# A change to a kernel

A Trainium2 kernel in raw Bass. Each change is traced through the code before it is run; then its result is given, and at the end why.

## The inputs

From the reference program:

~~~python
kernel_name = 'mk_gnn_preln_d2_gnn_r8_2fd842'
~~~

The reference program's inputs, by name, type and shape:

~~~text
x: float32 [6250, 128]
src: int32 [200000]
dst: int32 [200000]
edge_attr_128: float32 [200000, 128]
edge_weight: float32 [200000]
L0_gnn_W: float32 [128, 128]
L0_gnn_a: float32 [1, 256]
L1_gnn_W1: float32 [3, 128, 128]
L1_gnn_b1: float32 [3, 128]
L1_gnn_g_mlp: float32 [3, 128]
L1_gnn_be_mlp: float32 [3, 128]
L1_gnn_W2: float32 [3, 128, 128]
L1_gnn_b2: float32 [3, 128]
L1_gnn_g_out: float32 [3, 128]
L1_gnn_be_out: float32 [3, 128]
~~~

## The kernel

This version passes the check below. Parts that the changes do not touch are left out, as marked.

~~~python
from contextlib import ExitStack
import concourse.bass as bass
from concourse import mybir
ALU = mybir.AluOpType
ACT = mybir.ActivationFunctionType
AX = mybir.AxisListType
# ... lines 7 to 12 stand in the diff
NODES = 6250
EDGES = 200000
LAYERS = 3
BLOCKS = -(-NODES // P)
LAST = NODES - (BLOCKS - 1) * P
COLS = BLOCKS * P
CHUNK = 512
CHUNKS = -(-COLS // CHUNK)
BY_CHUNK = CHUNK // P
TAIL_BLOCKS = 3
SETTLE = 9
PART_LEAD = 2
ELU_AT = 5
TAIL_FROM = BLOCKS - TAIL_BLOCKS
# ... lines 27 to 32 stand in the diff
BY_BANK = CHUNK // ROW
FILLS = -(-BLOCKS // BY_BANK)
# ... lines 35 to 60 left out
G_TILES = 7
G_CHUNKS = BLOCKS // G_TILES
G_HALVES = 2 * G_CHUNKS
BUCKETS = 36
BANK = (0, 1, 2, 3, 4, 0, 1, 5, 2, 3, 0, 1, 4, 5)
HOT = (0, 1, 2, 3, 0, 1, 2)
BANKS, HOTS = max(BANK) + 1, max(HOT) + 1
def since(places):
# ... lines 69 to 77 stand in the diff
WINDOW_AT = 2
LOAD_AT = 6
# ... lines 80 to 82 left out
BY_UNIT = G_CHUNKS
G_UNITS = G_HALVES // BY_UNIT
# ... lines 85 to 87 left out
UNITS = WHOLE_UNITS + 1
# ... lines 89 to 92 left out
U_WINDOW = 64
OTHERS = GROUPS - BUCKETS
FAR_LOADED = 16 * (6 + 1 + REST_U + 2 + T - 1 - TAIL_T)
STEP = 1
# ... lines 97 to 109 left out
def build(nc, x, src, dst, edge_attr, edge_weight, W, a, W1, b1, g_mlp, be_mlp, W2, b2, g_out, be_out, out):
    ctx = ExitStack()
    with ctx:
        def sb(name, shape, dt=F32):
            return ctx.enter_context(nc.sbuf_tensor(name, shape, dt))
        def sem(name):
            return ctx.enter_context(nc.semaphore(name))
        att_rows = nc.dram_tensor("att_rows", (ATT_ROWS, PARTS * ROW), BF16).ap()
# ... lines 118 to 121 left out
        gin_rows = [nc.dram_tensor(f"gin_rows{n}", (NODES, D), F32).ap() for n in range(LAYERS)]
# ... lines 123 to 129 left out
        nodes = sb("nodes", [P, BLOCKS, D])
# ... lines 131 to 140 left out
        ident = sb("ident", [P, P])
# ... lines 142 to 145 left out
        lane_one = sb("lane_one", [P, 1])
# ... lines 147 to 152 left out
        stat = sb("stat", [P, 7, BLOCKS])
        ln = sb("ln", [P, BLOCKS, 6])
        ln_mv = sb("ln_mv", [P, BLOCKS, 2])
# ... lines 156 to 176 left out
        def placed(name, shape, dt, at):
            size = (2 if dt == BF16 else 4)
            for n in shape[1:]:
                size *= n
            end = at + -(-size // 32) * 32
            assert OVER <= at and end <= TOP, (name, at, end)
            return nc.alloc_sbuf_tensor_at(name, shape, dt, offset=at), end
        SORTED_AT = TOP - 42528
        low, at = placed("low", [P, 2, BLOCKS * GROUPS], F32, SORTED_AT)
        abuf, at = placed("abuf", [P, 2, HALF_T, D], F32, at)
        ridx, at = placed("ridx", [P, GROUPS, T], I32, at)
        att, at = placed("att", [P, BLOCKS, ROW], F32, SORTED_AT)
        unit_dst, at = placed("unit_dst", [P, UNITS, U], F32, at)
        far_by_group, at = placed("far_by_group", [P, OTHERS, T], F32, at)
        assert at <= TOP - 6368
        row_part = ridx[:, :, :].bitcast(F32)
        fld, at = placed("fld", [P, FIELDS, GROUPS, T], BF16, OVER)
        iota_b, at = placed("iota_b", [P, BLOCKS, T], BF16, at)
        hi_bf, at = placed("hi_bf", [P, GROUPS, T], BF16, at)
# ... lines 196 to 198 left out
        src_i, at = placed("src_i", [P, GROUPS, T], I32, SORT_AT)
        dst_i, at = placed("dst_i", [P, GROUPS, T], I32, at)
        wgt, at = placed("wgt", [P, GROUPS, T], F32, at)
        part_i, LAST_AT = placed("part_i", [P, GROUPS, T], I32, at)
        last_part, at = placed("last_part", [P, BLOCKS, ROW], BF16, LAST_AT)
        assert at <= SORTED_AT, (at, SORTED_AT, nc.sbuf_base)
        blk_hot = []
        at = SORT_AT
# ... lines 207 to 209 left out
        scan, at = placed("scan", [P, BLOCKS, OH_T], BF16, at)
        keep_mask, at = placed("keep_mask", [P, BLOCKS, OH_T], BF16, at)
        first_hot, at = placed("pos_hot0", [P, T, P], BF16, at)
        assert at <= LAST_AT, (at, LAST_AT)
        second_hot, at = placed("pos_hot1", [P, T, P], BF16, WORK_AT)
        pos_hot = (first_hot, second_hot)
        second_field, at = placed("field1", [P, FIELDS * BLOCKS, T], BF16, at)
        field = (sums[:, COLUMNS:COLUMNS + FIELDS * BLOCKS * T // 2].bitcast(BF16).rearrange("p (f t) -> p f t", t=T), second_field)
        stage, at = placed("stage", [P, 2, P], F32, at)
# ... lines 219 to 223 left out
        turned_hot, at = placed("turned_hot", [P, 2, GROUPS * P], BF16, OVER)
        val, at = placed("val", [P, A_SLOTS, A_TILES, SUM], F32, at)
        src_hot, at = placed("src_hot", [P, A_SLOTS, A_TILES, P], F32, at)
        h_win, at = placed("h_win", [P, GROUPS, PARTS * ROW], BF16, at)
        z, at = placed("z", [P, 3, A_SLOTS, A_TILES], F32, at)
        lx, at = placed("lx", [P, STEP, ROW], F32, at)
        ly, at = placed("ly", [P, STEP, ROW], F32, at)
        lhot, at = placed("lhot", [P, STEP, P], F32, at)
        lidx, at = placed("lidx", [P, 4, STEP], I32, at)
        lsm, at = placed("lsm", [P, 5, STEP], F32, at)
        own, at = placed("own", [P, TAIL_BLOCKS, D], F32, at)
        elu, at = placed("elu", [P, TAIL_BLOCKS, D], F32, at)
        places, at = placed("places", [P, GROUPS + 1], F32, at)
        list_f, at = placed("list_f", [1, GROUPS + 1], F32, at)
# ... lines 238 to 252 stand in the diff
        attr = sums[:, 0:COLS].rearrange("p (b d) -> p b d", d=D)
        left_over = sums[:, 0:COLUMNS].rearrange("p (g t) -> p g t", t=T)
        two_parts = agg0[:, 0:BLOCKS * ROW].bitcast(BF16).rearrange("p (b t c) -> p b t c", t=2, c=ROW)
        low_lo, low_w = low[:, 0, :], low[:, 1, :]
        ps = ctx.enter_context(nc.psum_tensor("ps", [P, 8, CHUNK], F32))
# ... lines 258 to 263 left out
        s_var, s_std, s_scaled = sem("variance_ready"), sem("deviation_ready"), sem("scale_ready")
        s_normed = [sem(f"normed{n}") for n in range(2)]
        s_turned, s_copied = sem("turned"), sem("turned_copied")
        TURNS = {t: k * CHUNKS for k, t in enumerate(["att_in", "gin_in"] + [f"gin_out{n}" for n in range(LAYERS)])}
# ... lines 268 to 279 left out
        s_thot, s_given, s_zl, s_ez, s_e = sem("turned_hot_ready"), sem("rows_given"), sem("leaky_ready"), sem("exp_ready"), sem("e_ready")
        s_shot, s_val, s_added, s_kept = sem("src_hot_ready"), sem("val_ready"), sem("val_summed"), sem("block_kept")
# ... lines 282 to 290 stand in the diff
        s_ug, s_ua = [sem(f"unit_gathered{k}") for k in range(2)], [sem(f"unit_attr_loaded{k}") for k in range(2)]
        s_uraw, s_umsg, s_uhot, s_usum, s_uagg = sem("unit_raw_ready"), sem("unit_message_ready"), sem("unit_hot_ready"), sem("unit_used"), sem("unit_added")
        s_lg = [{t: sem(f"gleft_{t}{n}") for t in ("loaded", "gathered", "raw", "msg", "hot", "win", "added", "done")} for n in range(LAYERS)]
        s_left_added = sem("left_messages_added")
        s_mm, s_mmk, s_mmv = sem("product"), sem("product_kept"), sem("product_kept_by_dve")
        s_bnv, s_bns, s_bnp, s_act = sem("bn_var"), sem("bn_std"), sem("bn_scale"), sem("normed_kept")
        s_out = sem("own_rows_loaded_then_out_stored")
# ... lines 298 to 301 left out
        def rows_of(t, c):
# ... lines 303 to 308 stand in the diff
            return [(b, LAST if b == BLOCKS - 1 else P) for b in range(4 * c, min(4 * c + 4, BLOCKS))]
        def chunks_before(n, m):
            return (2 * n + m) * CHUNKS
        def kept_by_dve(m, c):
            return m == 1 and c % 3 != 1
        def wait_kept(eng, n, m, c):
# ... lines 315 to 317 left out
            eng.wait_ge(s_mmv if by_dve else s_mmk, count)
        PIECES = ((0, 13), (13, 25), (25, 37), (37, BLOCKS))
        LEFT_READY, LAST_READY = (1, 2, 4, 6), (3, 5, 7, 8)
        ALL_ROWS = 16 * (2 * len(PIECES) + 1)
        def left_of(n):
            begin, end = PIECES[n]
# ... lines 324 to 341 left out
        def normed(eng, c):
            if c % 2 == 0:
                eng.wait_ge(s_normed[1], c // 2 + 1)
            else:
                eng.wait_ge(s_normed[0], CHUNKS + c // 2 + 1)
# ... lines 347 to 355 left out
        def of_place(n, g, k, whole, rest):
            p = half_place(k)
            of_layer = whole * len(range(p, UNITS, 2)) + (rest - whole if (UNITS - 1) % 2 == p else 0)
            last = rest if isinstance(g, int) and unit(g, k) == UNITS - 1 else whole
# ... lines 360 to 366 left out
        def window_at(reg):
# ... lines 368 to 379 stand in the diff
            sp.dma_start(nodes[0:LAST, BLOCKS - 1, :], x[whole:NODES]).then_inc(s_nodes, 16)
# ... lines 381 to 419 left out
            rows = att_rows[0:COLS].rearrange("(b p) c -> p b c", p=P)
            sp.dma_start(att_rows[COLS:ATT_ROWS], zeros[:, 0:PARTS * ROW // 2].bitcast(BF16)).then_inc(s_att_row, 16)
            def store_first(n):
                begin, end = PIECES[n]
# ... lines 424 to 466 left out
            def load_left(columns, done, freed):
                most = listed(rounds_i, slice(0, 1), GROUPS + 1)
                with sp.Fori(0, most) as j:
                    g, steps = listed(group_i, bass.ds(j, 1), GROUPS), listed(steps_i, bass.ds(j, 1), STEPS)
                    with sp.Fori(0, steps) as s:
                        sp.wait_ge(freed, STEPS * j + s + 1)
                        with nc.allow_non_contiguous_dma(reason="one edge to a partition"):
                            for to, of in columns:
                                sp.dma_start(to, of[:, bass.ds(g * T + s * STEP, STEP)]).then_inc(done, 16)
            load_left(((lidx[:, 0, :], left_src), (lidx[:, 1, :], left_dst), (lsm[:, 0, :], left_w), (lsm[:, 1, :], left_u)),
# ... lines 477 to 490 stand in the diff
                             slots[at, :, c * G_TILES * D:(c + 1) * G_TILES * D].rearrange("o p e -> (o p) e")).then_inc(s_attr[c], 16)
            def load_unit(n, i, k):
                sp.wait_ge(s_usum, n * UNITS + unit(i, k) - 1 + 2)
                u = unit(i, k)
                if isinstance(i, int) and u == UNITS - 1:
# ... lines 496 to 498 left out
                else:
                    of = edge_attr[UNITS_AT:REST_AT].rearrange("(u p k) d -> u p (k d)", p=P, k=U)
                    of = of[slice(u, u + 1) if isinstance(u, int) else bass.ds(u, 1)]
                    sp.dma_start(unit_attr[:, half_place(k), :, :].rearrange("p k d -> p (k d)"), of.rearrange("o p e -> (o p) e")).then_inc(s_ua[half_place(k)], 16)
            def load_group(n, i):
                for h in range(G_HALVES):
                    if h % 2 == 0:
                        load_chunk(n, i, h // 2)
                    if h % BY_UNIT == LOAD_AT and unit_at(i, h) is not None:
# ... lines 508 to 516 stand in the diff
                load_group(n, BUCKETS - 1)
                load_left(((gidx[:, 0, :], left_src), (gidx[:, 1, :], left_dst), (gidx[:, 2, :], left_eid), (gsm[:, 0, :], left_v)),
# ... lines 519 to 528 stand in the diff
            pool.memset(ident[:, :], 1.0)
            pool.memset(tri[:, :], 1.0).then_inc(s_const, 1)
            pool.wait_ge(s_const, 1)
            pool.affine_select(out=ident[:, :], in_=ident[:, :], compare_op=ALU.is_equal, fill=0.0,
# ... lines 533 to 548 left out
            for k in range(3):
                first = P - 2 * BLOCKS if k == 0 else 0
# ... lines 551 to 571 left out
            def gather_left(gathers, ready, each, done):
                most = listed(rounds_i, slice(0, 1), GROUPS + 1)
                with pool.Fori(0, most) as j:
                    steps = listed(steps_i, bass.ds(j, 1), STEPS)
                    with pool.Fori(0, steps) as s:
                        pool.wait_ge(ready, 16 * each * (STEPS * j + s + 1))
                        pool.sem_inc(s_pool, 1)
                        for k in range(STEP):
                            for to, of, idx in gathers:
                                pool.indirect_dma_start(out=to[:, k, :], out_offset=None, in_=of,
                                                        in_offset=bass.IndirectOffsetOnAxis(ap=idx[:, k:k + 1], axis=0)).then_inc(done, 16)
# ... lines 583 to 587 left out
            pool.wait_ge(s_kept, LEFT_AT + 2)
# ... lines 589 to 600 stand in the diff
                            gather_left(((gx, gin_rows[n], gidx[:, 0, :]), (gy, edge_attr, gidx[:, 2, :])), s_lg[n]["loaded"], 4, s_lg[n]["gathered"])
                        u = unit(i, k)
                        pool.wait_ge(s_uraw, n * UNITS + u - 1 + 2)
                        for t in range(tiles_of(i, k)):
                            half = G_HALVES * i + BY_UNIT * k + t - GATHER_LEAD
                            pool.wait_ge(s_used, G_HALVES * (n * BUCKETS + 1) + half)
                            pool.indirect_dma_start(out=unit_x[:, half_place(k), t, :], out_offset=None, in_=gin_rows[n],
                                                    in_offset=bass.IndirectOffsetOnAxis(ap=unit_src[:, u, t:t + 1], axis=0)).then_inc(s_ug[half_place(k)], 16)
        @block.scalar
        def _(act):
            act.wait_ge(s_w_turned, 1)
            act.activation(W_turned[:, :], ps[:, 7, 0:D], ACT.Copy).then_inc(s_w_kept, 1)
            act.wait_ge(s_w_turned, 2)
            act.activation(W_sb[:, D:ROW], ps[:, 7, 0:2], ACT.Copy).then_inc(s_w_kept, 1)
# ... lines 615 to 737 left out
            for c in range(A_CHUNKS):
                weigh(BLOCKS - 1, c, False)
                if c == ELU_AT:
                    settle(BLOCKS - 1 - LEFT_AT, False)
                    act.dma_start(own[:, :, :], h_rows[TAIL_FROM * P:COLS, 0:D].rearrange("(b p) c -> p b c", p=P)).then_inc(s_out, 16)
            act.wait_ge(s_elu, TAIL_FROM + 2)
            act.activation(elu[:, :, :], sums_of(TAIL_FROM, BLOCKS)[:, :, 0:D], ACT.Exp).then_inc(s_expm, 1)
            act.wait_ge(s_var, 2)
            act.activation(stat[:, 4, :], stat[:, 3, :], ACT.Sqrt).then_inc(s_std, 1)
# ... lines 747 to 753 stand in the diff
                w = width(c)
# ... lines 755 to 781 stand in the diff
                    act.activation(attr[:, first:first + tiles, :], attr[:, first:first + tiles, :], ACT.Relu).then_inc(s_msg, 1)
                def message_of_unit(i, k):
                    tiles = tiles_of(i, k)
                    act.wait_ge(s_uraw, n * UNITS + unit(i, k) + 1 + 2)
                    act.activation(unit_attr[:, half_place(k), 0:tiles, :], unit_attr[:, half_place(k), 0:tiles, :], ACT.Relu).then_inc(s_umsg, 1)
                def left_message():
                    with act.Fori(0, listed(rounds_i, slice(0, 1), GROUPS + 1)) as j:
# ... lines 789 to 807 stand in the diff
                group_of(BUCKETS - 1)
                def keep(m, c):
                    to, w = (flat, agg)[m], width(c)
                    act.wait_ge(s_mm, chunks_before(n, m) + c + 1)
                    act.activation(to[:, c * CHUNK:c * CHUNK + w], ps[:, 4 + c % 4, 0:w], ACT.Identity,
                                   bias=par[:, 3 * m, n:n + 1]).then_inc(s_mmk, 1)
                def normalise(m, c):
                    to, w = (flat, agg)[m], width(c)
# ... lines 816 to 821 stand in the diff
                    act.wait_ge(s_bnv, 2 * n + m + 1)
                    act.activation(bn_t[:, 1:2], bn_t[:, 0:1], ACT.Sqrt).then_inc(s_bns, 1)
                    act.wait_ge(s_bnp, 2 * n + m + 1)
                    for c in range(CHUNKS):
# ... lines 826 to 835 stand in the diff
            def link(ins):
                steps[0] += 1
                ins.then_inc(s_step, 1)
                vec.wait_ge(s_step, steps[0])
            def moments(begin):
                for b in range(begin, BLOCKS):
                    ins = vec.bn_stats(ln[:, b, :], nodes[:, b, :])
# ... lines 843 to 846 left out
                vec.tensor_scalar(stat[:, 3, :], ln_mv[:, :, 1], LN_EPS, None, ALU.add).then_inc(s_var, 1)
            vec.memset(zeros[:, :], 0.0)
            vec.memset(nodes[96:P, BLOCKS - 1, :], 0.0).then_inc(s_pad, 1)
# ... lines 850 to 904 left out
            def leave(n):
                begin, end = PIECES[n]
# ... lines 907 to 910 left out
            def last_of(n):
                begin, end = PIECES[n]
# ... lines 913 to 1006 left out
            def settle(p, c):
# ... lines 1008 to 1010 left out
                rows, total = sums[:, at], sums[:, slice(p * SUM + D, p * SUM + SUM) if isinstance(p, int) else bass.ds(p * SUM + D, 1)]
                node = nodes[:, slice(p, p + 1) if isinstance(p, int) else bass.ds(p, 1), :].rearrange("p o d -> p (o d)")
                done = SETTLE * p
# ... lines 1014 to 1099 left out
            vec.sem_inc(s_la["done"], 1)
            vec.wait_ge(s_list, 1)
            with vec.Fori(0, listed(rounds_i, slice(0, 1), GROUPS + 1)) as j:
                windows = listed(windows_i, bass.ds(j, 1), BLOCKS)
                with vec.Fori(0, listed(steps_i, bass.ds(j, 1), STEPS)) as s:
# ... lines 1105 to 1115 left out
                    with vec.Fori(0, windows) as w:
# ... lines 1117 to 1120 left out
                        part = sums[:, bass.ds(w * SUM, SUM)]
                        vec.tensor_tensor(part, part, ps[:, 7, 0:SUM], ALU.add).then_inc(s_la["added"], 1)
                        vec.wait_ge(s_la["added"], BLOCKS * q + w + 1)
                    vec.sem_inc(s_la["done"], 1)
# ... lines 1125 to 1131 left out
            rows = sums_of(TAIL_FROM, BLOCKS)
# ... lines 1133 to 1147 left out
            link(vec.tensor_tensor(nodes[:, of, :], nodes[:, of, :], elu[:, :, :], ALU.add))
# ... lines 1149 to 1151 left out
            link(vec.reciprocal(stat[:, 5, :], stat[:, 4, :]))
            vec.scalar_tensor_tensor(stat[:, 6, :], ln_mv[:, :, 0], -1.0, stat[:, 5, :], ALU.mult, ALU.mult).then_inc(s_scaled, 1)
            vec.memset(agg[:, NODES:AGG_COLS], 0.0)
# ... lines 1155 to 1164 stand in the diff
            vec.sem_inc(s_agg, 1)
            vec.sem_inc(s_uraw, 2)
            vec.sem_inc(s_uagg, 1)
            vec.sem_inc(s_used, G_HALVES)
# ... lines 1169 to 1187 stand in the diff
                    vec.wait_ge(s_used, halves_before + G_HALVES * g + 2 * c + 2 - 2 * HOT_SINCE[c] + G_HALVES)
                    vec.tensor_tensor(dst_hot[:, HOT[c], :, :], iota_one[:, :].unsqueeze(1).to_broadcast([P, G_TILES, P]),
                                      dl.rearrange("p o b -> p (o b)").unsqueeze(2).to_broadcast([P, G_TILES, P]), ALU.is_equal).then_inc(s_dhot, 1)
                def add_attributes(i, h):
                    first, tiles = half_of(h)
                    if h % 2 == 0:
                        vec.wait_ge(s_attr[h // 2], 16 * (n * BUCKETS + i + 1))
                    vec.wait_ge(s_gath, halves_before + G_HALVES * i + h + 1 + G_HALVES)
                    vec.tensor_tensor(attr[:, first:first + tiles, :], ps[:, BANK[h], 0:tiles * D].rearrange("p (b d) -> p b d", d=D),
                                      attr[:, first:first + tiles, :], ALU.add).then_inc(s_pre, 1)
                def add_window(g):
                    vec.wait_ge(s_used, halves_before + G_HALVES * (g + 1) + G_HALVES)
                    base = vec.value_load(base_i[0:1, slice(g, g + 1) if isinstance(g, int) else bass.ds(g, 1)], min_val=0, max_val=NODES - 1)
                    part = agg[:, bass.ds(window_at(base), WINDOW)]
                    vec.tensor_tensor(part, part, ps[:, 7, 0:WINDOW], ALU.add).then_inc(s_agg, 1)
                def add_unit(i, k):
                    u, tiles = unit(i, k), tiles_of(i, k)
# ... lines 1205 to 1212 left out
                def add_unit_window(i, k):
# ... lines 1214 to 1217 left out
                    part = agg[:, bass.ds(window_at(base), U_WINDOW)]
                    vec.tensor_tensor(part, part, ps[:, 6, 0:U_WINDOW], ALU.add).then_inc(s_uagg, 1)
                def add_left():
                    with vec.Fori(0, listed(rounds_i, slice(0, 1), GROUPS + 1)) as j:
                        windows = listed(windows_i, bass.ds(j, 1), BLOCKS)
                        with vec.Fori(0, listed(steps_i, bass.ds(j, 1), STEPS)) as s:
# ... lines 1224 to 1228 left out
                            with vec.Fori(0, windows) as w:
# ... lines 1230 to 1234 left out
                                part = agg[:, bass.ds(w * P, P)]
                                vec.tensor_tensor(part, part, ps[:, 6, 0:P], ALU.add).then_inc(s_lg[n]["added"], 1)
                                vec.wait_ge(s_lg[n]["added"], BLOCKS * q + w + 1)
                            vec.sem_inc(s_lg[n]["done"], 1)
                    vec.sem_inc(s_left_added, 1)
                def group_of(i, more, first=False):
                    last = isinstance(i, int) and i == BUCKETS - 1
                    for h in range(G_HALVES):
                        c = h // 2
                        if last and h == LAST_LEFT:
                            add_left()
                        if h % 2 == 0:
# ... lines 1247 to 1254 stand in the diff
                                turn_sources(i + 1, c + TURN_LEAD - G_HALVES // 2)
                        k = unit_at(i, h)
                        if h == WINDOW_AT and not first:
                            add_window(i - 1)
                        if h == BY_UNIT + KEEP_AT and unit_at(i, 0) is not None:
                            add_unit_window(i, 0)
                        if h == KEEP_AT and not (isinstance(i, int) and (i == 0 or unit_at(i - 1, BY_UNIT) is None)):
# ... lines 1262 to 1271 stand in the diff
                    group_of(i, True)
                group_of(BUCKETS - 1, False)
                add_window(BUCKETS - 1)
                add_unit_window(BUCKETS - 1, 1)
                def keep(m, c):
                    to, w = (flat, agg)[m], width(c)
                    vec.wait_ge(s_mm, chunks_before(n, m) + c + 1)
                    vec.tensor_scalar(to[:, c * CHUNK:c * CHUNK + w], ps[:, 4 + c % 4, 0:w], par[:, 3 * m, n:n + 1], None,
                                      ALU.add).then_inc(s_mmv, 1)
                for m in range(2):
# ... lines 1282 to 1284 left out
                    for c in range(CHUNKS):
# ... lines 1286 to 1289 left out
                        ins = vec.bn_stats(bn[:, c, :], to[:, c * CHUNK:c * CHUNK + w])
# ... lines 1291 to 1293 left out
                    vec.wait_ge(s_bns, 2 * n + m + 1)
                    link(vec.reciprocal(bn_t[:, 2:3], bn_t[:, 1:2]))
# ... lines 1296 to 1318 stand in the diff
            pe.wait_ge(s_const, 2)
            pe.wait_ge(s_attw, 32)
            pe.transpose(ps[:, 7, 0:D], W_sb[:, 0:D], ident[:, :]).then_inc(s_w_turned, 1)
# ... lines 1322 to 1326 left out
            for b in range(BLOCKS):
                c = b // BY_BANK
                pe.wait_ge(s_copied, b // BY_CHUNK + 1)
# ... lines 1330 to 1418 left out
            def sum_left(ready, hot_ready, done, product):
                with pe.Fori(0, listed(rounds_i, slice(0, 1), GROUPS + 1)) as j:
                    windows = listed(windows_i, bass.ds(j, 1), BLOCKS)
                    with pe.Fori(0, listed(steps_i, bass.ds(j, 1), STEPS)) as s:
                        q = STEPS * j + s
                        with pe.Fori(0, windows) as w:
                            pe.wait_ge(ready, q + 1)
                            pe.wait_ge(hot_ready, BLOCKS * q + w + 1)
                            for k in range(STEP):
                                ins = product(k)
                            ins.then_inc(done, 1)
            pe.wait_ge(s_list, 1)
            sum_left(s_la["val"], s_la["hot"], s_la["win"],
                     lambda k: pe.matmul(ps[:, 7, 0:SUM], lhot[:, k, :], lx[:, k, 0:SUM], start=(k == 0), stop=(k == STEP - 1)))
# ... lines 1433 to 1439 stand in the diff
            pe.sem_inc(s_usum, 2)
            for n in range(LAYERS):
                pe.wait_ge(s_copied, TURNS["gin_in" if n == 0 else f"gin_out{n - 1}"] + CHUNKS)
                halves_before, units_before = n * BUCKETS * G_HALVES, n * UNITS
                def gather(i, h):
                    first, tiles = half_of(h)
                    if h % 2 == 0:
                        pe.wait_ge(s_sturned, (halves_before + G_HALVES * i + h) // 2 + 1 if isinstance(i, int)
# ... lines 1448 to 1459 stand in the diff
                    c = h // 2
                    pe.wait_ge(s_msg, halves_before + G_HALVES * i + h + 1)
                    if h % 2 == 0:
                        pe.wait_ge(s_dhot, halves_before // 2 + G_HALVES // 2 * i + c + 1)
# ... lines 1464 to 1470 left out
                def sum_unit(i, k):
                    u, tiles = unit(i, k), tiles_of(i, k)
# ... lines 1473 to 1482 left out
                def group_of(i, more):
                    last = isinstance(i, int) and i == BUCKETS - 1
                    for h in range(G_HALVES):
                        if last and h == LAST_LEFT:
                            sum_left_messages()
                        if h + G_LEAD < G_HALVES:
                            gather(i, h + G_LEAD)
                        elif more:
                            gather(i + 1, h + G_LEAD - G_HALVES)
                        sum_half(i, h)
                        if h % BY_UNIT == SUM_AT and unit_at(i, h) is not None:
                            if last and unit_at(i, h) == 1:
                                pe.wait_ge(s_left_added, n + 1)
                            sum_unit(i, unit_at(i, h))
                for h in range(G_LEAD):
                    gather(0, h)
                group_of(0, True)
                group_of(1, True)
                with pe.Fori(2, BUCKETS - 1) as i:
                    group_of(i, True)
# ... lines 1503 to 1509 stand in the diff
                        w = width(c)
                        if m == 1:
                            pe.wait_ge(s_act, chunks_before(n, 0) + c + 1)
                        if c >= 4:
                            wait_kept(pe, n, m, c - 4)
# ... lines 1515 to 1521 stand in the diff
    import numpy as _np
# ... lines 1523 to 1535 left out
~~~

## The check

Each version is built for the chip and then run in the instruction-level simulator with its race detector on. The run must end, and the outputs must be finite and agree with the reference within bounds. A version can fail by a data race, a semaphore race, a deadlock, NaN or inf, wrong values, a read of memory that it has not written, or a refusal by the build. The simulator fills memory that was never written with NaN and refuses most reads of bytes that still belong to an earlier tile.

## Change 1, to the kernel above

~~~diff
--- before.py
+++ after.py
@@ -7,6 +7,7 @@
 F32 = mybir.dt.float32
 I32 = mybir.dt.int32
 BF16 = mybir.dt.bfloat16
+F32R = mybir.dt.float32r
 RED = bass.bass_isa.ReduceOp
 P = 128
 D = 128
@@ -27,6 +28,7 @@
 OWN_LOADS = BLOCKS - TAIL_BLOCKS + 1
 WINDOW = 128
 PARTS = 3
+HALVES = 2
 ROW = D + 2
 SUM = D + 1
 S1, S2 = D, D + 1
@@ -69,9 +71,10 @@
     n = len(places)
     return [next(d for d in range(1, n + 1) if places[(k - d) % n] == places[k]) for k in range(n)]
 BANK_SINCE, HOT_SINCE = since(BANK), since(HOT)
+STAGES = 7
 G_LEAD = 3
 FIRST = 4
-TURN_LEAD = 3
+TURN_LEAD = min(HOT_SINCE)
 ADD_AT = 3
 SUM_AT = 4
 KEEP_AT = 0
@@ -238,15 +241,18 @@
         assert at <= SORTED_AT, (at, SORTED_AT, nc.sbuf_base)
         agg, at = placed("agg", [P, AGG_COLS], F32, OVER)
         flat, at = placed("flat", [P, COLS], F32, at)
-        x_parts, end = placed("x_parts", [P, PARTS, BLOCKS, D], BF16, at)
+        x_high, end = placed("x_high", [P, BLOCKS, D], F32R, at - 4 * COLS)
+        x_low, end = placed("x_low", [P, BLOCKS, D], F32R, at)
         dst_hot, at = placed("dst_hot", [P, HOTS, G_TILES, P], F32, end)
-        src_turned, at = placed("src_turned", [P, BLOCKS * P], BF16, at)
+        src_rows, at = placed("src_rows", [P, BLOCKS * P], BF16, at)
+        src_turned, at = placed("src_turned", [P, HOTS, G_TILES * P], F32R, at)
+        x_stage, _ = placed("x_stage", [P, STAGES, CHUNK], F32, at)
         unit_x, at = placed("unit_x", [P, 2, U, D], F32, at)
         unit_attr, at = placed("unit_attr", [P, 2, U, D], F32, at)
         unit_hot, at = placed("unit_hot", [P, 2, U, U_WINDOW], F32, at)
-        ghot, at = placed("ghot", [P, STEP, P], F32, at)
-        gx, at = placed("gx", [P, STEP, D], F32, at)
-        gy, at = placed("gy", [P, STEP, D], F32, at)
+        of_moments, of_stat = ln[:, :, :].rearrange("p b s -> p (b s)"), stat[:, :, :].rearrange("p k b -> p (k b)")
+        gx, gy = (of_moments[:, k * D:(k + STEP) * D].rearrange("p (s d) -> p s d", d=D) for k in range(2))
+        ghot = of_stat[:, 0:STEP * P].rearrange("p (s d) -> p s d", d=P)
         gidx, at = placed("gidx", [P, 3, STEP], I32, at)
         gsm, at = placed("gsm", [P, 2, STEP], F32, at)
         work = sums[:, 0:COLS]
@@ -282,9 +288,9 @@
         s_z = sem("z_ready")
         s_elu, s_expm, s_settled = sem("elu_in_ready"), sem("elu_exp_ready"), sem("block_settled")
         s_la = {t: sem(f"left_{t}") for t in ("loaded", "gathered", "z", "zl", "ez", "e", "val", "hot", "win", "added", "done", "masked")}
-        s_gin_row = sem("gin_rows_stored")
+        s_gin_row = [sem(f"gin_rows_stored{k}") for k in range(2)]
         s_lo, s_attr = s_win[0:G_CHUNKS], [sem(f"slot_attr_loaded{c}") for c in range(G_CHUNKS)]
-        s_part, s_rest, s_last = sem("part_ready"), sem("rest_ready"), sem("last_part_ready")
+        s_high, s_low = sem("high_part_ready"), sem("low_part_ready")
         s_sturned, s_gath, s_pre, s_msg, s_dhot = sem("src_turned_ready"), sem("rows_gathered"), sem("message_summed"), sem("message_ready"), sem("dst_hot_ready")
         s_used, s_agg = sem("message_used"), sem("window_added")
         s_far = sem("units_loaded_then_far_edges_stored")
@@ -303,6 +309,17 @@
             if c == CHUNKS - 1:
                 return t[0:LAST, c * CHUNK:c * CHUNK + D]
             return t[:, c * CHUNK:(c + 1) * CHUNK].rearrange("p (b d) -> p b d", d=D)
+        def staged(c):
+            if c == CHUNKS - 1:
+                return x_stage[0:LAST, c % STAGES, 0:D]
+            return x_stage[:, c % STAGES, :].rearrange("p (b d) -> p b d", d=D)
+        def part_of(t, c):
+            return t[0:LAST, BLOCKS - 1, :] if c == CHUNKS - 1 else t[:, BY_CHUNK * c:BY_CHUNK * (c + 1), :]
+        def rows_stored(n, c):
+            return 16 * (n * len(range(c % 2, CHUNKS, 2)) + c // 2 + 1)
+        def all_stored(eng, n):
+            for c in (CHUNKS - 2, CHUNKS - 1):
+                eng.wait_ge(s_gin_row[c % 2], rows_stored(n, c))
         def width(c):
             return min(CHUNK, NODES - c * CHUNK)
         def blocks_of(c):
@@ -368,12 +385,18 @@
             return nc.s_assert_within(reg, 0, NODES - 1, skip_runtime_bounds_check_because="a window begins at a destination")
         @block.sync
         def _(sp):
-            def store_rows(to, ready, done):
+            def store_rows(n, of, ready):
                 for c in range(CHUNKS):
                     ready(c)
-                    rows = to[c * CHUNK:min((c + 1) * CHUNK, NODES)]
-                    sp.dma_start(rows if c == CHUNKS - 1 else rows.rearrange("(b p) d -> p b d", p=P),
-                                 rows_of(flat, c)).then_inc(done, 16)
+                    if c >= 2:
+                        sp.wait_ge(s_gin_row[c % 2], rows_stored(n, c - 2))
+                    rows = gin_rows[n][c * CHUNK:min((c + 1) * CHUNK, NODES)]
+                    sp.dma_start(rows if c == CHUNKS - 1 else rows.rearrange("(b p) d -> p b d", p=P), of(c)).then_inc(s_gin_row[c % 2], 16)
+            def store_out(ready):
+                for c in range(CHUNKS):
+                    ready(c)
+                    rows = out[c * CHUNK:min((c + 1) * CHUNK, NODES)]
+                    sp.dma_start(rows if c == CHUNKS - 1 else rows.rearrange("(b p) d -> p b d", p=P), rows_of(flat, c)).then_inc(s_out, 16)
             sp.wait_ge(s_pad, 1)
             whole = (BLOCKS - 1) * P
             sp.dma_start(nodes[:, 0:BLOCKS - 1, :], x[0:whole].rearrange("(b p) d -> p b d", p=P)).then_inc(s_nodes, 16)
@@ -477,14 +500,15 @@
                       s_la["loaded"], s_la["done"])
             for k in range(LOADS_THEN, len(loads)):
                 load_half(k)
-            store_rows(gin_rows[0], lambda c: normed(sp, c), s_gin_row)
+            store_rows(0, lambda c: rows_of(work, c), lambda c: normed(sp, c))
             slots = attr_table[0:TRASH].rearrange("(g p b) d -> g p (b d)", p=P, b=BLOCKS)
             sources = rows_by_group.rearrange("g b s -> g (b s)")
             def load_chunk(n, g, c):
                 at = slice(g, g + 1) if isinstance(g, int) else bass.ds(g, 1)
                 done = n * BUCKETS + g
-                sp.wait_ge(s_gath, G_HALVES * done + 2 * c + 2 - G_HALVES + G_HALVES)
-                sp.dma_start(src_turned[:, c * G_TILES * P:(c + 1) * G_TILES * P],
+                if not isinstance(g, int) or done > 0:
+                    sp.wait_ge(s_sturned, G_CHUNKS * done + c + 1 - G_CHUNKS)
+                sp.dma_start(src_rows[:, c * G_TILES * P:(c + 1) * G_TILES * P],
                              sources[at, c * G_TILES * P:(c + 1) * G_TILES * P].rearrange("o e -> (o e)").partition_broadcast(P)).then_inc(s_lo[c], 16)
                 sp.wait_ge(s_used, G_HALVES * done + 2 * c + 2 - G_HALVES + G_HALVES)
                 sp.dma_start(attr[:, c * G_TILES:(c + 1) * G_TILES, :].rearrange("p b d -> p (b d)"),
@@ -508,9 +532,14 @@
                         load_unit(n, i, unit_at(i, h))
             for k in range(2):
                 sp.wait_ge(s_scat[k], scattered(len(loads) - 1 - (len(loads) - 1 - k) % 2))
-            sp.wait_ge(s_var, 2)
+            sp.wait_ge(s_turned, TURNS["gin_in"] + CHUNKS)
+            sp.wait_ge(s_low, CHUNKS)
+            all_stored(sp, 0)
             load_group(0, 0)
             for n in range(LAYERS):
+                if n > 0:
+                    sp.wait_ge(s_low, CHUNKS * (n + 1))
+                    all_stored(sp, n)
                 load_group(n, 1)
                 with sp.Fori(2, BUCKETS - 1) as i:
                     load_group(n, i)
@@ -519,10 +548,9 @@
                           s_lg[n]["loaded"], s_lg[n]["done"])
                 if n + 1 < LAYERS:
                     load_group(n + 1, 0)
-                to, done = (gin_rows[n + 1], s_gin_row) if n + 1 < LAYERS else (out, s_out)
-                store_rows(to, lambda c: sp.wait_ge(s_copied, TURNS[f"gin_out{n}"] + c + 1), done)
-            for n in range(LAYERS):
-                sp.wait_ge(s_gin_row, 16 * CHUNKS * (n + 1))
+                    store_rows(n + 1, staged, lambda c: sp.wait_ge(s_copied, TURNS[f"gin_out{n}"] + c + 1))
+                else:
+                    store_out(lambda c: sp.wait_ge(s_copied, TURNS[f"gin_out{n}"] + c + 1))
             sp.wait_ge(s_out, 16 * (CHUNKS + OWN_LOADS))
         @block.gpsimd
         def _(pool):
@@ -589,12 +617,8 @@
             for k in range(LOADS_THEN, len(loads)):
                 scatter_half(k)
             for n in range(LAYERS):
-                for c in range(G_CHUNKS):
-                    of = slice(c * G_TILES, (c + 1) * G_TILES)
-                    pool.wait_ge(s_part, 2 * (G_CHUNKS * n + c) + 2)
-                    pool.tensor_tensor(x_parts[:, 2, of, :], unit_x[:, c % 2, :, :], x_parts[:, 1, of, :], ALU.subtract).then_inc(s_last, 1)
-                pool.wait_ge(s_last, G_CHUNKS * (n + 1))
-                pool.wait_ge(s_gin_row, 16 * CHUNKS * (n + 1))
+                pool.wait_ge(s_low, CHUNKS * (n + 1))
+                all_stored(pool, n)
                 for i in range(BUCKETS):
                     for k in [unit_at(i, h) for h in range(0, G_HALVES, BY_UNIT) if unit_at(i, h) is not None]:
                         if i == BUCKETS - 1 and k == 1:
@@ -747,7 +771,7 @@
             act.wait_ge(s_scaled, 1)
             for c in range(0, CHUNKS, 2):
                 for b, _ in blocks_of(c):
-                    ins = act.activation(flat[:, b * D:(b + 1) * D], nodes[:, b, :], ACT.Relu, bias=stat[:, 6, b:b + 1], scale=stat[:, 5, b:b + 1])
+                    ins = act.activation(work[:, b * D:(b + 1) * D], nodes[:, b, :], ACT.Relu, bias=stat[:, 6, b:b + 1], scale=stat[:, 5, b:b + 1])
                 ins.then_inc(s_normed[1], 1)
             def keep_columns(c):
                 act.wait_ge(s_turned, TURNS["gin_in"] + c + 1)
@@ -755,27 +779,12 @@
                 act.activation(agg[:, c * CHUNK:c * CHUNK + w], ps[:, 6 + c % 2, 0:w], ACT.Copy).then_inc(s_copied, 1)
             act.wait_ge(s_small, 128)
             for n in range(LAYERS):
-                rows = flat[:, :].rearrange("p (b d) -> p b d", d=D)
-                def first_part(c):
-                    of = slice(c * G_TILES, (c + 1) * G_TILES)
-                    last = min((c + 1) * G_TILES - 1, BLOCKS - 1) // BY_CHUNK
-                    if n == 0:
-                        for t in (last - 1, last):
-                            normed(act, t)
-                    else:
-                        act.wait_ge(s_copied, TURNS[f"gin_out{n - 1}"] + last + 1)
-                    act.activation(x_parts[:, 0, of, :], rows[:, of, :], ACT.Copy).then_inc(s_part, 1)
-                def second_part(c):
-                    of = slice(c * G_TILES, (c + 1) * G_TILES)
-                    act.wait_ge(s_rest, G_CHUNKS * n + c + 1)
-                    act.activation(x_parts[:, 1, of, :], unit_x[:, c % 2, :, :], ACT.Copy).then_inc(s_part, 1)
-                first_part(0)
-                for c in range(PART_LEAD):
-                    if n == 0:
-                        for t in range(c * CHUNKS // PART_LEAD, (c + 1) * CHUNKS // PART_LEAD):
-                            keep_columns(t)
-                    second_part(c)
-                    first_part(c + 1)
+                if n == 0:
+                    for c in range(CHUNKS):
+                        normed(act, c)
+                        of = slice(BY_CHUNK * c, min(BY_CHUNK * (c + 1), BLOCKS))
+                        act.activation(x_high[:, of, :], work.rearrange("p (b d) -> p b d", d=D)[:, of, :], ACT.Copy).then_inc(s_high, 1)
+                        keep_columns(c)
                 def message(i, h):
                     first, tiles = half_of(h)
                     act.wait_ge(s_pre, G_HALVES * n * BUCKETS + G_HALVES * i + h + 1 + BANKS)
@@ -789,19 +798,14 @@
                         with act.Fori(0, listed(steps_i, bass.ds(j, 1), STEPS)) as s:
                             act.wait_ge(s_lg[n]["raw"], STEPS * j + s + 1)
                             act.activation(gx[:, :, :], gx[:, :, :], ACT.Relu).then_inc(s_lg[n]["msg"], 1)
-                def group_of(i, parts=False):
+                def group_of(i):
                     for h in range(G_HALVES):
                         if isinstance(i, int) and i == BUCKETS - 1 and h == LAST_LEFT:
                             left_message()
                         message(i, h)
-                        c = h // 2 + PART_LEAD
-                        if parts and h % 2 == 1 and c < G_CHUNKS:
-                            second_part(c)
-                            if c + 1 < G_CHUNKS:
-                                first_part(c + 1)
                         if h % BY_UNIT == ADD_AT and unit_at(i, h) is not None:
                             message_of_unit(i, unit_at(i, h))
-                group_of(0, True)
+                group_of(0)
                 group_of(1)
                 with act.Fori(2, BUCKETS - 1) as i:
                     group_of(i)
@@ -816,6 +820,10 @@
                     act.activation(to[:, c * CHUNK:c * CHUNK + w], to[:, c * CHUNK:c * CHUNK + w],
                                    ACT.Identity if m == 1 and n == LAYERS - 1 else ACT.Relu,
                                    bias=bn_t[:, 5:6], scale=bn_t[:, 3:4]).then_inc(s_act, 1)
+                def high_part(c):
+                    act.wait_ge(s_turned, TURNS[f"gin_out{n}"] + c + 1)
+                    of = ps[0:LAST, 6 + c % 2, 0:D] if c == CHUNKS - 1 else ps[:, 6 + c % 2, :].rearrange("p (b d) -> p b d", d=D)
+                    act.activation(part_of(x_high, c), of, ACT.Copy).then_inc(s_high, 1)
                 for c in range(CHUNKS):
                     keep(0, c)
                 for m in range(2):
@@ -826,10 +834,15 @@
                         normalise(m, c)
                         if m == 0 and c >= 2 and not kept_by_dve(1, c - 2):
                             keep(1, c - 2)
+                        if m == 1 and c >= 2 and n + 1 < LAYERS:
+                            high_part(c - 2)
                     if m == 0:
                         for c in range(CHUNKS - 2, CHUNKS):
                             if not kept_by_dve(1, c):
                                 keep(1, c)
+                    elif n + 1 < LAYERS:
+                        for c in range(CHUNKS - 2, CHUNKS):
+                            high_part(c)
         @block.vector
         def _(vec):
             steps = [0]
@@ -1155,10 +1168,10 @@
             for c in range(1, CHUNKS, 2):
                 last = min((c + 1) * BY_CHUNK, BLOCKS)
                 for b in range(c * BY_CHUNK, last):
-                    ins = vec.tensor_scalar(flat[:, b * D:(b + 1) * D], nodes[:, b, :], ln_mv[:, b, 0:1], stat[:, 5, b:b + 1],
+                    ins = vec.tensor_scalar(work[:, b * D:(b + 1) * D], nodes[:, b, :], ln_mv[:, b, 0:1], stat[:, 5, b:b + 1],
                                             ALU.subtract, ALU.mult)
                 link(ins)
-                rows = flat[:, c * CHUNK:last * D]
+                rows = work[:, c * CHUNK:last * D]
                 vec.tensor_scalar(rows, rows, 0.0, None, ALU.max).then_inc(s_normed[0], 1)
             vec.wait_ge(s_small, 128)
             vec.sem_inc(s_pre, BANKS)
@@ -1169,19 +1182,17 @@
             for k in range(2):
                 vec.wait_ge(s_scat[k], scattered(len(loads) - 1 - (len(loads) - 1 - k) % 2))
             for n in range(LAYERS):
-                rows = flat[:, :].rearrange("p (b d) -> p b d", d=D)
                 halves_before, units_before = n * BUCKETS * G_HALVES, n * UNITS
                 vec.sem_inc(s_lg[n]["done"], 1)
-                def rest(c):
-                    of = slice(c * G_TILES, (c + 1) * G_TILES)
-                    vec.wait_ge(s_part, 2 * G_CHUNKS * n + (1 if c == 0 else 2 * c + 1))
-                    if c >= 2:
-                        vec.wait_ge(s_last, G_CHUNKS * n + c - 1)
-                    vec.tensor_tensor(unit_x[:, c % 2, :, :], rows[:, of, :], x_parts[:, 0, of, :], ALU.subtract).then_inc(s_rest, 1)
+                def low_part(c):
+                    vec.wait_ge(s_high, c + 1)
+                    of = slice(BY_CHUNK * c, min(BY_CHUNK * (c + 1), BLOCKS))
+                    vec.tensor_tensor(x_low[:, of, :], work.rearrange("p (b d) -> p b d", d=D)[:, of, :], x_high[:, of, :], ALU.subtract).then_inc(s_low, 1)
                 def turn_sources(i, c):
-                    of = src_turned[:, c * G_TILES * P:(c + 1) * G_TILES * P]
                     vec.wait_ge(s_lo[c], 16 * (n * BUCKETS + i + 1 + A_TILES))
-                    vec.tensor_scalar(of, of, lane_one[:, 0:1], None, ALU.is_equal).then_inc(s_sturned, 1)
+                    vec.wait_ge(s_gath, halves_before + G_HALVES * i + 2 * c + 2 - 2 * HOT_SINCE[c] + G_HALVES)
+                    vec.tensor_scalar(src_turned[:, HOT[c], :], src_rows[:, c * G_TILES * P:(c + 1) * G_TILES * P], lane_one[:, 0:1], None,
+                                      ALU.is_equal).then_inc(s_sturned, 1)
                 def point_targets(g, c):
                     dl = dl_slot[:, :].rearrange("p (b g) -> p g b", g=BUCKETS)
                     dl = dl[:, g:g + 1, c * G_TILES:(c + 1) * G_TILES] if isinstance(g, int) else dl[:, bass.ds(g, 1), c * G_TILES:(c + 1) * G_TILES]
@@ -1247,8 +1258,6 @@
                             point_targets(i, c)
                         add_attributes(i, h)
                         if h % 2 == 1:
-                            if first and c + PART_LEAD < G_CHUNKS:
-                                rest(c + PART_LEAD)
                             if c + TURN_LEAD < G_HALVES // 2:
                                 turn_sources(i, c + TURN_LEAD)
                             elif more:
@@ -1262,10 +1271,11 @@
                             add_unit_window(i - 1, 1)
                         if h % BY_UNIT == ADD_AT and k is not None:
                             add_unit(i, k)
-                rest(0)
+                if n == 0:
+                    for c in range(CHUNKS):
+                        low_part(c)
                 for c in range(TURN_LEAD):
                     turn_sources(0, c)
-                rest(1)
                 group_of(0, True, first=True)
                 group_of(1, True)
                 with vec.Fori(2, BUCKETS - 1) as i:
@@ -1296,23 +1306,34 @@
                     link(vec.tensor_tensor(bn_t[:, 3:4], bn_t[:, 2:3], par[:, 3 * m + 1, n:n + 1], ALU.mult))
                     link(vec.tensor_tensor(bn_t[:, 4:5], bn_mv[:, 0:1], bn_t[:, 3:4], ALU.mult))
                     vec.tensor_tensor(bn_t[:, 5:6], par[:, 3 * m + 2, n:n + 1], bn_t[:, 4:5], ALU.subtract).then_inc(s_bnp, 1)
+                def low_of_staged(c):
+                    vec.wait_ge(s_high, CHUNKS * (n + 1) + c + 1)
+                    vec.wait_ge(s_copied, TURNS[f"gin_out{n}"] + c + 1)
+                    vec.tensor_tensor(part_of(x_low, c), staged(c), part_of(x_high, c), ALU.subtract).then_inc(s_low, 1)
                 name = f"gin_out{n}"
                 for c in range(CHUNKS):
                     vec.wait_ge(s_turned, TURNS[name] + c + 1)
                     of = ps[0:LAST, 6 + c % 2, 0:D] if c == CHUNKS - 1 else ps[:, 6 + c % 2, :].rearrange("p (b d) -> p b d", d=D)
                     if n == LAYERS - 1:
                         at = nodes[0:LAST, BLOCKS - 1, :] if c == CHUNKS - 1 else nodes[:, BY_CHUNK * c:BY_CHUNK * (c + 1), :]
-                        ins = vec.tensor_tensor(rows_of(flat, c), of, at, ALU.add)
+                        vec.tensor_tensor(rows_of(flat, c), of, at, ALU.add).then_inc(s_copied, 1)
                     else:
-                        ins = vec.tensor_copy(rows_of(flat, c), of)
-                    ins.then_inc(s_copied, 1)
+                        if c >= STAGES:
+                            vec.wait_ge(s_gin_row[(c - STAGES) % 2], rows_stored(n + 1, c - STAGES))
+                        vec.tensor_copy(staged(c), of).then_inc(s_copied, 1)
+                        if c >= 1:
+                            low_of_staged(c - 1)
+                if n + 1 < LAYERS:
+                    low_of_staged(CHUNKS - 1)
         @block.tensor
         def _(pe):
-            def turn(name, of, ready):
+            def turn(name, of, ready, more=None):
                 for c in range(CHUNKS):
                     ready(c)
                     if c >= 2:
                         pe.wait_ge(s_copied, TURNS[name] + c - 1)
+                        if more is not None:
+                            more(c - 2)
                     for b, size in blocks_of(c):
                         ins = of(b, size, ps[:, 6 + c % 2, (b % 4) * P:(b % 4 + 1) * P])
                     ins.then_inc(s_turned, 1)
@@ -1433,7 +1454,7 @@
             with pe.Fori(LEFT_AT, BLOCKS - 1) as b:
                 block_of(b, True)
             block_of(BLOCKS - 1, False)
-            turn("gin_in", lambda b, size, to: pe.transpose(to[:, 0:P], flat[:, b * D:(b + 1) * D], ident[:, :]),
+            turn("gin_in", lambda b, size, to: pe.transpose(to[:, 0:P], work[:, b * D:(b + 1) * D], ident[:, :]),
                  lambda c: normed(pe, c))
             pe.wait_ge(s_small, 128)
             pe.sem_inc(s_gath, G_HALVES)
@@ -1448,12 +1469,12 @@
                                    else halves_before // 2 + G_HALVES // 2 * i + h // 2 + 1)
                     pe.wait_ge(s_pre, halves_before + G_HALVES * i + h + 1 - BANK_SINCE[h] + BANKS)
                     if isinstance(i, int) and i == 0 and h < G_HALVES:
-                        pe.wait_ge(s_last, G_CHUNKS * n + h // 2 + 1)
+                        pe.wait_ge(s_low, CHUNKS * n + (first + tiles - 1) // BY_CHUNK + 1)
                     for k in range(tiles):
                         b = first + k
-                        for part in range(PARTS):
-                            ins = pe.matmul(ps[:, BANK[h], k * D:(k + 1) * D], src_turned[:, b * P:(b + 1) * P], x_parts[:, part, b, :],
-                                            start=(k == 0 and part == 0), stop=(k == tiles - 1 and part == PARTS - 1))
+                        hot = src_turned[:, HOT[h // 2], b % G_TILES * P:(b % G_TILES + 1) * P]
+                        pe.matmul(ps[:, BANK[h], k * D:(k + 1) * D], hot, x_high[:, b, :], start=(k == 0), stop=False)
+                        ins = pe.matmul(ps[:, BANK[h], k * D:(k + 1) * D], hot, x_low[:, b, :], start=False, stop=(k == tiles - 1))
                     ins.then_inc(s_gath, 1)
                 def sum_half(i, h):
                     first, tiles = half_of(h)
@@ -1503,7 +1524,6 @@
                 group_of(BUCKETS - 1, False)
                 pe.wait_ge(s_agg, (n + 1) * BUCKETS + 1)
                 pe.wait_ge(s_uagg, (n + 1) * UNITS + 1)
-                pe.wait_ge(s_gin_row, 16 * CHUNKS * (n + 1))
                 for m in range(2):
                     of, w_sb = (agg, W1_sb) if m == 0 else (flat, W2_sb)
                     for c in range(CHUNKS):
@@ -1515,7 +1535,8 @@
                         pe.matmul(ps[:, 4 + c % 4, 0:w], w_sb[:, n, :], of[:, c * CHUNK:c * CHUNK + w],
                                   start=True, stop=True).then_inc(s_mm, 1)
                 turn(f"gin_out{n}", lambda b, size, to: pe.transpose(to[0:size, :], agg[:, b * P:b * P + size], ident[:, :]),
-                     lambda c: pe.wait_ge(s_act, chunks_before(n, 1) + c + 1))
+                     lambda c: pe.wait_ge(s_act, chunks_before(n, 1) + c + 1),
+                     (lambda c: pe.wait_ge(s_high, CHUNKS * (n + 1) + c + 1)) if n + 1 < LAYERS else None)
 _INS = ["x", "src", "dst", "edge_attr_128", "edge_weight", "L0_gnn_W", "L0_gnn_a", "L1_gnn_W1", "L1_gnn_b1",
         "L1_gnn_g_mlp", "L1_gnn_be_mlp", "L1_gnn_W2", "L1_gnn_b2", "L1_gnn_g_out", "L1_gnn_be_out"]
 def kernel(**inputs):
~~~

### Trace

1. Hunks in order.
- F32R, HALVES, STAGES=7 are added, and TURN_LEAD becomes min(HOT_SINCE).
- Placement: `x_high` is laid at `at - 4 * COLS`, and `x_low`, `src_rows`, a four-slot `src_turned` and `x_stage` follow. gx and gy become views of `ln`, and ghot a view of `stat`.
- Semaphores: `s_gin_row` is split in two; s_part, s_rest and s_last give way to s_high and s_low.
- Helpers: staged, part_of, rows_stored, all_stored.
- SP: store_rows, store_out, load_chunk, and the waits before the groups.
- Pool: the third part goes; it now waits on s_low and the stores.
- ACT: normalised rows go to `work`; x_high is made at layer 0; high_part runs at layer ends.
- DVE: low_part, turn_sources, staged copies, low_of_staged.
- PE: turn has `more`, gather uses two F32R products, and the s_gin_row wait before the MLP is removed.

2. Numbers: BLOCKS 49, LAST 106, COLS 6272, CHUNKS 13, G_CHUNKS 7, G_HALVES 14. For HOT=(0,1,2,3,0,1,2), since gives (3,3,3,7,4,4,4). The minimum is 3, so TURN_LEAD keeps its value.

3. Does the space fit? Old: x_parts 37632, src_turned 12544, ghot, gx and gy 1536, together 51712. New: x_low 25088, src_rows 12544, src_turned 4*7*128*4 = 14336, together 51968. Growth is 256 bytes. OVER, TOP and AGG_COLS are left out, so the total cannot be formed.

4. x_high starts at flat's start, since 25088 is a multiple of 32, and the two are the same bytes. Layer 0 writes x_high from `work`, and flat is not used then. At the layer's end `keep(0, c)` overwrites it after `act.wait_ge(s_mm, ...)`. PE issues that product after all gathers, and matmuls complete in program order. high_part then writes the bytes again in the m=1 loop. There s_bnv for m=1 has needed every m=1 product, so flat's last PE reader is done. The alias holds.

5. Could partitions 106 to 127 of block 48 be unwritten? Layer 0 writes all 128 from padded nodes, whose variance has LN_EPS added. Later layers leave finite flat values there (width(12)=106 columns on all partitions) or old x_high values. The one-hot rows for those sources are zero, so finite stale data adds nothing.

6. `work` is also attr's memory. SP's first load_group waits for s_turned of gin_in + 13 (PE reads), s_low 13 (DVE reads, and ACT through s_high), and all_stored(sp, 0). Stores: chunk 2 waits on s_gin_row[0] at 16 before issue, chunk 12 on 96. all_stored waits 96 on slot 1 and 112 on slot 0. At most one DMA is in flight per semaphore, so each threshold identifies complete data. Before ACT or DVE writes `work`, the sums readers are behind s_scaled and ACT's own earlier Exp.

7. x_stage is 14336 bytes. Half of the old scratch slice has seven tiles, so U is 7 and x_stage covers unit_x and unit_attr exactly. Can a unit load land there while it is in use? load_group(n+1, 0) runs before the stores. unit_at is left out, but the printed test `i == 0 or unit_at(i - 1, BY_UNIT) is None` and the old scratch use in group 0 suggest that group 0 has no unit. Group 1 waits for s_low and all_stored on SP, and Pool's gathers wait for both too. On the way in, the copy waits for s_turned, behind all PE unit sums.

8. Reuse in x_stage: chunk 7 takes slot 0 after `wait_ge(s_gin_row[0], rows_stored(n + 1, 0))`, which is 128 for n=0. low_of_staged(0) came earlier on DVE, before copy 2, whose `s_copied` count low_of_staged(2) waits for ahead of chunk 7. Chunk 12 takes slot 5 after chunk 5's store. SP's store 0 needs only s_copied, so no ring of waits appears.

9. Turn loop: PE turn(c) needs copy(c-2) and high(c-2). ACT's high(c-2) follows normalise(c) and needs turned(c-2). DVE at c copies c, then needs high(c-1), which needs turned(c-1) and normalise(c+1). None needs a later turn, so it progresses. Counts: layer 0 makes 13 s_high, then the end makes 14 to 26; low_of_staged(c) waits for 14+c. Correct.

10. May PE overwrite bank 7 or 6 at the next layer before high_part(11) or (12) has read it? Early gathers use banks 0 to 5. sum_half(0, 0) waits for s_msg, and ACT's message follows all high_parts in its FIFO. Closed.

11. Within the turn, DVE's tensor_copy and ACT's high_part both read bank 6+c%2 after the same s_turned value. Nothing orders the two reads. The Trainium skill, page PSUM, says that even two reads from different engines in one bank and quadrant collide on silicon. The timing delays ACT by up to two normalisations, but does not forbid overlap. Both accesses are reads of settled data. If the detector counts read against read, this fails as B; the code cannot show that it does.

12. turn_sources slots: group 0, c=0 needs s_gath 10 against the initial 14. c=4, run at h=3, needs 16, the gathers of halves 0 and 1, long issued. c=6 at h=7 needs 20, half 5, gathered at PE's h=2. Next group's c=0 runs at h=9 and needs chunk 4's halves 8 and 9, which add_attributes(i, 9) waited for. Middle groups repeat this. The next layer begins after every gather.

13. src_rows reload: load_chunk waits for s_sturned 7*done+c-6, the conversion of the same chunk one group earlier. Conversions run in chunk order, so the count names it.

14. Products: both operands are F32R, written as F32R by ACT or DVE. start is only on the first high product of a bank, so later columns overwrite, and each low product adds. 128 columns each fit a bank. A high part plus a remainder keeps accuracy near fp32. s_low covers (48//4)+1 = 13 for the last half.

15. gx and gy take 256 of ln's 294 floats, ghot 128 of stat's 343. ln's readers finished before s_scaled; the stat rows still read by scaling begin at 245. The gather writes after s_low. The removed PE wait protected flat from the store, which now reads work or x_stage. s_part, s_rest and s_last have no printed user left.

16. Forecast: semaphore counts, aliases and slots close. The riskiest new write is x_high over flat, closed by the s_bnv wait before the m=1 normalisation. What remains is the unordered pair of reads in banks 6 and 7, first in rank, then the unseen 256 bytes. A pass is the more likely result.

Verdict before the run: it passes the check (chance of passing: 66 in 100).

### Result

The version failed with a data race.

~~~text
PsumBankConflict: PSUM bank conflict (core 0): Activation READ(ps) and the earlier DVE READ(ps) both use PSUM bank 6, partitions 0-31, and nothing orders them: the earlier instruction is DVE instruction #5060 and engine Activation is only synchronized with DVE instructions through #5059.
Prior Instruction I-19388 : DVE TensorCopy wait:S[turned]>=27 out=[dt.float32@x_stage_97_set:[[3584, 128], [1, 512]]] in=[dt.float32@ps_set+3072:[[4096, 128], [1, 512]]]  update:S[turned_copied]++1
Current Instruction I-15304 : ACT Activation wait:S[turned]>=27 out=[dt.float32r@x_high_92_set:[[6272, 128], [1, 512]]] in=[dt.float32@ps_set+3072:[[4096, 128], [1, 512]], 0, 1, 0] func=ActivationFunctionType.Copy  update:S[high_part_ready]++1
~~~

## Trying a fix

Step 11 found this. In `high_part(0)` and DVE's `tensor_copy` of layer 0, both waits are `S[turned]>=27` (26 + 1), and both read bank 6. DVE's #5060 is that copy, while ACT knows DVE only through #5059. ACT must wait for `s_copied` before reading.

~~~diff
--- before.py
+++ after.py
@@ -823,4 +823,5 @@
                 def high_part(c):
                     act.wait_ge(s_turned, TURNS[f"gin_out{n}"] + c + 1)
+                    act.wait_ge(s_copied, TURNS[f"gin_out{n}"] + c + 1)
                     of = ps[0:LAST, 6 + c % 2, 0:D] if c == CHUNKS - 1 else ps[:, 6 + c % 2, :].rearrange("p (b d) -> p b d", d=D)
                     act.activation(part_of(x_high, c), of, ACT.Copy).then_inc(s_high, 1)
~~~

The new wait puts each ACT read after DVE's copy of the same chunk, and within the turn PE's `more` keeps the next use of that bank behind `s_high`. DVE issues copy c before `low_of_staged(c)` asks for `s_high`, so no ring of waits forms. `s_copied` already counts these copies for SP. No space changes. The remaining risk is a second fault behind the first, in the aliases of `flat` or `x_stage`. Chance of passing: 79 in 100.

The patched version read memory that it had not written, or went out of bounds.

~~~text
RuntimeError: Attempt to read data for sbuf tensor x_high_92 (id: 94) accessed memory that's potentially conflicting with
  - flat_91 (line 186, 
~~~

### A second try, on top of the first

The bank conflict is gone; a second fault that it hid shows. The message, cut after "line 186,", says that a read of `x_high` met bytes owned by `flat`. In layer 0 `x_high` is written on all partitions. At the layer's end `keep(0, 12)` writes `flat` columns 6144 to 6249 on all 128 partitions over block 48. `high_part(12)` then rewrites only `0:LAST`, partitions 0 to 105. The next layer's `gather` reads `x_high[:, b, :]` whole, so partitions 106 to 127 still belong to `flat`. Step 5 weighed finiteness, not ownership. The line at fault is the `0:LAST` case of `high_part`. All 128 partitions must be written. Chunk 10 filled bank 6 on all of them, so a whole read gives finite data, which zero one-hot rows cancel. `x_low` overlies no such tensor and keeps its layer 0 values.

~~~diff
--- before.py
+++ after.py
@@ -824,6 +824,7 @@
                     act.wait_ge(s_turned, TURNS[f"gin_out{n}"] + c + 1)
                     act.wait_ge(s_copied, TURNS[f"gin_out{n}"] + c + 1)
-                    of = ps[0:LAST, 6 + c % 2, 0:D] if c == CHUNKS - 1 else ps[:, 6 + c % 2, :].rearrange("p (b d) -> p b d", d=D)
-                    act.activation(part_of(x_high, c), of, ACT.Copy).then_inc(s_high, 1)
+                    of = ps[:, 6 + c % 2, 0:D] if c == CHUNKS - 1 else ps[:, 6 + c % 2, :].rearrange("p (b d) -> p b d", d=D)
+                    to = x_high[:, BLOCKS - 1, :] if c == CHUNKS - 1 else part_of(x_high, c)
+                    act.activation(to, of, ACT.Copy).then_inc(s_high, 1)
                 for c in range(CHUNKS):
                     keep(0, c)
~~~

Every byte of block 48 that `gather` reads is then written as `x_high` after `flat` was last used. The waits on `s_turned` and `s_copied` cover the wider read, and PE's earlier write of chunk 10 precedes chunk 12 in its queue. No count or space changes. The risks are a similar ownership fault where `x_stage` overlies `unit_x` and `unit_attr`, whose tail loads are left out, and a nonzero one-hot row above partition 105. Chance of passing: 77 in 100.

The patched version passed the check.

The run confirms both patches together, though not on a chip. The wait removes the bank conflict, and both patches keep the change's parts. The wider write meets the ownership rule of the check but brings no new node data: partitions 106 to 127 of block 48 then hold chunk 10's leftovers instead of older finite values, and zero one-hot rows have to cancel either. That those rows are zero rests on the lines that fill `rows_by_group`, which are left out. No run tested the first wait beyond the next fault, or the second hunk alone. "All 128 partitions must be written" is too strong: block 48's products could take rows `0:LAST` of both operands (not run). The kept `s_turned` wait is now redundant.

## Why change 1 failed

The deciding rule is in the Trainium skill, page PSUM: two engines on one bank and quadrant collide, reads against reads included. Before the change one engine read each of these transposed chunks: ACT in `keep_columns`, DVE in the copies at a layer's end. `more` holds back PE's next write but does not order the two readers.

The second fault falls under another rule of the check: bytes placed under two names belong to the tensor that wrote them last, and most reads through the other name, a matmul's among them, are refused even if the value is finite and multiplied by zero. `x_parts` used to lie behind `flat`, so no write to `flat` touched it.

A chip can be harmed by the first fault: the page reports error 1004 and wrong data for colliding ACT and DVE reads. For c = 0, two normalisations may separate them. At c = 12 ACT has no normalisation left before its read, so the two reads can overlap there too (not run). The second fault is one of the check: if the one-hot rows are zero, a chip adds nothing from those bytes.

The trace in hindsight. Step 11 found the exact pair and cited the rule, then discounted it: "If the detector counts read against read, this fails as B; the code cannot show that it does." It had just stated that reads collide on silicon, and the check fails a version for a data race. "Both accesses are reads of settled data" is no defence under a bank rule. Step 16 put the pair first among what remained open, yet still called a pass more likely. Its "semaphore counts, aliases and slots close" is also false for the alias of `x_high` and `flat`: the s_bnv wait orders the rewrite, but the rewrite misses partitions 106 to 127.

Step 5 found the bytes of the second fault, "finite flat values there", and asked only whether their values did harm. The check also refuses most reads of bytes that belong to an earlier tile, so "finite stale data adds nothing" did not close the case. Step 4's "The alias holds" covers the order of uses but not the partitions that `high_part(12)` left unwritten. Step 14's "written as F32R by ACT or DVE" is too wide for the same partitions. The patched version writes them.

To carry over. When a change adds a second engine's read of a PSUM bank in the same quadrant, look for an order between the two reads, by a direct wait or through a chain of waits; a shared producer semaphore, and a producer that waits for both, do not give one. When two tensors share bytes, check that each read covers only partitions and columns rewritten under its own name, not merely finite ones.
